# A change to a kernel

A Trainium2 kernel in raw Bass. Each change is traced through the code before it is run; then its result is given, and at the end why.

## The inputs

From the reference program:

~~~python
kernel_name = 'mk_adaln_ffn_d2_seqx_r4_14c0d7'
~~~

The reference program's inputs, by name, type and shape:

~~~text
x: float32 [8, 256, 256]
cond_8: float32 [8, 8]
L0_cond_W_base: float32 [256, 256]
L0_cond_b_base: float32 [256]
L0_cond_As: float32 [8, 16, 256]
L0_cond_Bs: float32 [8, 256, 16]
L0_ffn_ln_g: float32 [256]
L0_ffn_ln_b: float32 [256]
L0_ffn_aw1: float32 [256, 1024]
L0_ffn_ab1: float32 [1024]
L0_ffn_aw2: float32 [1024, 256]
L0_ffn_ab2: float32 [256]
L0_ffn_gate_w: float32 [256, 6]
L0_ffn_gate_b: float32 [6]
L0_ffn_ew1: float32 [6, 256, 512]
L0_ffn_eb1: float32 [6, 512]
L0_ffn_ew2: float32 [6, 512, 256]
L0_ffn_eb2: float32 [6, 256]
L0_ffn_gens: float32 [4, 256, 256]
L0_ffn_gc_w: float32 [512, 1]
L0_ffn_gc_b: float32 [1]
L1_cond_weight: float32 [8, 256, 256]
L1_cond_mask: float32 [256, 256]
L1_cond_bias: float32 [256]
L1_ffn_router_w: float32 [256, 14]
L1_ffn_rms_w: float32 [14, 256]
L1_ffn_w1: float32 [14, 256, 512]
L1_ffn_w2: float32 [14, 512, 256]
L1_ffn_rms_w_s: float32 [2, 256]
L1_ffn_w1_s: float32 [2, 256, 512]
L1_ffn_w2_s: float32 [2, 512, 256]
~~~

## The kernel

This version passes the check below. Parts that the changes do not touch are left out, as marked.

~~~python
import math
from contextlib import ExitStack
import concourse.bass as bass
import numpy as np
from concourse import mybir
F32 = mybir.dt.float32
I32 = mybir.dt.int32
U32 = mybir.dt.uint32
ALU = mybir.AluOpType
ACT = mybir.ActivationFunctionType
AX = mybir.AxisListType
RMAX = bass.bass_isa.ReduceOp.max
P = 128
B, TOK, D = 8, 256, 256
T = B * TOK
NT = T // P
PER_BATCH = TOK // P
KC = D // P
HID = 512
HC = HID // P
UNIT = KC * HID + HC * D
W2_AT = KC * HID
SLOTS = 16
TOPK = 2
BLK = 512
NBLK = T // BLK
GENS = 4
LANES = 16
TBLOCKS = D // LANES
WCHUNK = 1024
RWIDE = (NT * 7, NT * 14)
NWCHUNK = TBLOCKS * D // WCHUNK
GROUP = 4
NGROUPS = NT // GROUP
WARM_UP = 4
DENSE_BEFORE = (0, 2)
EXPERTS = (6, 14)
DENSE_SLOT = (8, 0)
EXPERT_SLOT = (10, 2)
def routed_tiles(n_experts):
    n = (TOPK * T + n_experts * (P - 1)) // P
    return n + n % 2
TILES = tuple(routed_tiles(e) for e in EXPERTS)
_Q = math.sqrt(177.0)
# ... lines 45 to 52 left out
CONSTS = {}
# ... lines 54 to 56 left out
NCONSTS = sum(n for _, n in CONSTS.values())
ROWS = {}
# ... lines 59 to 62 left out
NROWS = sum(n for _, n in ROWS.values())
COLS = {}
# ... lines 65 to 68 left out
NCOLS = sum(n for _, n in COLS.values())
class Step:
    def __init__(self, n, k, i=None):
        self.n, self.k, self.i = n, k, i
    def has(self, lag):
        return self.i is not None or 0 <= self.k - lag < self.n
    def tile(self, lag):
        return self.k - lag + (0 if self.i is None else self.i * 2)
    def slot(self, lag):
        return (self.k - lag) % 2
    def turn(self, lag):
        return (self.k - lag) // 2 + (0 if self.i is None else self.i)
def unrolled(n, lags, step):
    for k in range(n + lags):
        step(Step(n, k))
def pipeline(eng, n, lags, step):
    lead = lags + 2 + lags % 2
    for k in range(lead):
        step(Step(n, k))
    with eng.Fori(0, (n - lead) // 2) as i:
        for k in range(2):
            step(Step(n, lead + k, i))
    for k in range(n, n + lags):
        step(Step(n, k))
class Chain:
    def __init__(self, eng, sem, per):
        self.eng, self.sem, self.per = eng, sem, per
        self.base, self.k = 0, 0
    def start(self, item):
        self.base, self.k = item * self.per, 0
    def did(self, instruction):
        self.k += 1
        assert self.k <= self.per
        instruction.then_inc(self.sem, 1)
    def wait(self):
        self.eng.wait_ge(self.sem, self.base + self.k)
    def then(self, instruction):
        self.did(instruction)
        self.wait()
def after(eng, sem, step, lag, back, per=1):
    if step.i is None and step.k - lag - back < 0:
        return
    eng.wait_ge(sem, (step.tile(lag) - back + 1) * per)
def two_layers(nc, x_rows, x_cols, cond, lora, rows, cols, units0, units1, eb1, eb2, gens, gens_t,
               w1c, mask1c, consts, identity2, out):
    ctx = ExitStack()
    with ctx:
        def sb(name, shape, dt=F32):
            return ctx.enter_context(nc.sbuf_tensor(name, shape, dt))
        def sem(name):
            return ctx.enter_context(nc.semaphore(name))
        queue = [nc.dram_tensor(f"queue{l}", (TILES[l] * P, D), F32, kind="Internal").ap() for l in range(2)]
        answer = [nc.dram_tensor(f"answer{l}", (TILES[l] * P, D), F32, kind="Internal").ap() for l in range(2)]
        wbot_dram = nc.dram_tensor("wbot", (B, D, D), F32, kind="Internal").ap()
        units = sb("units", [P, SLOTS, UNIT])
        z_all = sb("z_all", [P, NT, D])
        znt = sb("znt", [P, KC, T])
        res = sb("res", [P, NT, D])
# ... lines 127 to 137 left out
        top = sb("top", [P, NT, 8])
        top_i = sb("top_i", [P, NT, 8], U32)
        gate_w8 = sb("gate_w8", [P, TOPK, NT])
        pos_i = sb("pos_i", [P, TOPK, NT], I32)
        table = sb("table", [P, 2, max(TILES)], I32)
        small = sb("small", [P, 32])
# ... lines 144 to 152 left out
        def cn(name):
            at, n = CONSTS[name]
            return con[:, at:at + n]
        ident, upper, ones, lane_mask, iota_e, iota_t = (
            cn(n) for n in ("ident", "upper", "ones", "lanes", "iota_e", "iota_t"))
        def r(name):
            at, n = ROWS[name]
            return row[:, at:at + n]
        def cl(name):
            at, n = COLS[name]
            return col[:, at:at + n]
# ... lines 164 to 168 left out
        def cut(at, n):
            return ring[:, at:at + n], at + n
# ... lines 171 to 186 left out
        at = 0
        q_row = z_all[:, NT - 2:NT, :]
        v, at = cut(at, 2 * D)
        q_col = v.rearrange("p (s k t) -> p s k t", s=2, k=KC)
# ... lines 191 to 198 left out
        def mats(slot):
            return units[:, slot, :].rearrange("p (g k c) -> p g k c", g=GENS, k=KC)
        A_, AT_, A2_, TR_, PU_, V_ = (mats(s) for s in range(6))
        weff = units[:, 6:8, :].rearrange("p s n -> p (s n)").rearrange("p (b k o) -> p b k o", b=B, k=KC)
        eb1_sb = units[:, 6:8, :].rearrange("p s n -> p (s n)")[:, 0:EXPERTS[0] * HID]
        eb2_sb = z_all[:, 0:EXPERTS[0], :].rearrange("p e d -> p (e d)")
        wbot = units[:, 14:16, :].rearrange("p s n -> p (s n)").rearrange("p (b k o) -> p b k o", b=B, k=KC)
        cond_w = [weff, wbot]
# ... lines 207 to 223 left out
        for l, (slot, at) in enumerate(((7, EXPERTS[0] * HID - UNIT), (15, 0))):
            scratch.append(units[:, slot, at:at + 6 * RWIDE[l]].rearrange("p (a n) -> p a n", a=6))
        picked = sb("picked", [P, NT, TOPK])
        small_e = sb("small_e", [P, 4, 16])
        ps = [ctx.enter_context(nc.psum_tensor(f"ps{i}", [P, 512], F32)) for i in range(8)]
# ... lines 229 to 236 left out
        s_rows = sem("rows_loaded")
        s_xt = [sem(f"x_cols_loaded{i}") for i in range(NGROUPS)]
        s_x = [sem(f"x_rows_loaded{i}") for i in range(NGROUPS)]
        s_unit1 = [sem(f"unit1_{i}_loaded") for i in range(SLOTS)]
        s_wc = sem("masked_weights_loaded")
# ... lines 242 to 249 left out
        s_norm = sem("norm_steps")
        s_allmax = sem("norm_maximum")
        s_scaled = sem("gens_scaled")
        s_prod = sem("exp_products")
        s_tr = sem("exp_transposes")
        s_poly = sem("exp_polynomial_steps")
        s_low = sem("exp_low_terms")
        s_trc = sem("exp_transposes_copied")
        s_sqp = sem("square_products")
        s_sqc = sem("square_copied")
        s_sqt = sem("square_transposes")
        s_sqtc = sem("square_transposes_copied")
        s_rp = sem("rotation_products")
        s_rc = sem("rotation_copied")
        s_kron = sem("kron_made")
        s_wmul = sem("chunk_masked")
        s_wmm = sem("chunk_product")
        s_wev = sem("chunk_copied")
        s_rms = sem("unit_scaled")
        class Layer:
            pass
        L = []
        for l in range(2):
            y = Layer()
            y.cond_mm = sem(f"cond_product{l}")
            y.stat = sem(f"row_steps{l}")
            y.sq = sem(f"squares_summed{l}")
            y.pow = sem(f"rstd_steps{l}")
            y.norm = sem(f"normalised{l}")
            y.zt = sem(f"z_transposed{l}")
            y.ztc = sem(f"z_transpose_copied{l}")
            y.lg = sem(f"logits_product{l}")
            y.lgc = sem(f"logits_copied{l}")
            y.route = sem(f"route_steps{l}")
            y.expd = sem(f"route_exp{l}")
            y.ranked = sem(f"ranks_copied{l}")
            y.rank = sem(f"rank_products{l}")
            y.scat = [sem(f"rows_scattered{l}_{i}") for i in range(2)]
            y.qload = [sem(f"queue_tile_loaded{l}_{i}") for i in range(2)]
            y.qt = sem(f"queue_transposed{l}")
            y.qtc = sem(f"queue_transpose_copied{l}")
            y.h = sem(f"hidden_product{l}")
            y.hb = sem(f"hidden_biased{l}")
            y.ha = sem(f"hidden_activated{l}")
            y.ht = sem(f"hidden_transposed{l}")
            y.htc = sem(f"hidden_transpose_copied{l}")
            y.o = sem(f"answer_product{l}")
            y.oc = sem(f"answer_copied{l}")
            y.ostore = [sem(f"answer_stored{l}_{i}") for i in range(2)]
            y.gather = [sem(f"answers_gathered{l}_{g}") for g in range(NGROUPS)]
            y.dh = sem(f"dense_hidden_product{l}")
            y.da = sem(f"dense_hidden_activated{l}")
            y.do = sem(f"dense_product{l}")
            y.doc = sem(f"dense_copied{l}")
            L.append(y)
        s_res = sem("residual_added")
        s_dabel = sem("dense_output_steps")
        s_mixa = sem("mix_first")
        s_mix = sem("mix_both")
        s_mt = sem("mix_transposed")
        s_mtc = sem("mix_transpose_copied")
        s_rot = sem("rotated")
        s_dot = sem("gate_dot")
        s_sig = sem("gate_made")
        s_less = sem("mix_less_dense")
        s_x1 = sem("x1_made")
        s_xtr = sem("x1_transposed")
        s_xtc = sem("x1_transpose_copied")
        s_fin = sem("final_steps")
        FINAL_STEPS = 2
        DABEL_STEPS = 3
        ROW_STEPS = (3, 1)
        POW_STEPS = (2, 3)
        ENTRY_LAG = (0, 4)
        ROUTE_STEPS = (32, 37)
        HID_LAG, HT_LAG, OUT_LAG, STORE_LAG = 2, 3, 4, 5
        BOTH_STEP = 7
        SCALE_AT = 5
        EARLY = EXPERTS[0]
        def all_scattered(eng, y):
            eng.wait_ge(y.scat[0], 16 * TOPK * EARLY)
            eng.wait_ge(y.scat[1], 16 * TOPK * (NT - EARLY))
        block = ctx.enter_context(nc.Block())
        @block.sync
        def _(sp):
            sp.dma_start(crep[:, :], cond).then_inc(s_cond, 16)
            sp.dma_start(setup[:, 0:4 * D], lora).then_inc(s_cond, 16)
            sp.dma_start(A_, gens).then_inc(s_gens, 16)
            sp.dma_start(row[:, :], rows).then_inc(s_rows, 16)
            def load_x(g):
                at = slice(g * GROUP, (g + 1) * GROUP)
                sp.dma_start(x_all_t[:, at, :, :].rearrange("p t k j -> p t (k j)"),
                             x_cols[at, :, :].rearrange("t p n -> p t n")).then_inc(s_xt[g], 16)
                sp.dma_start(res[:, at, :], x_rows.rearrange("(t p) d -> p t d", p=P)[:, at, :]).then_inc(s_x[g], 16)
            load_x(0)
            sp.dma_start(con[:, :], consts).then_inc(s_small, 16)
            sp.dma_start(col[:, :], cols).then_inc(s_small, 16)
            for g in range(1, NGROUPS):
                load_x(g)
            sp.dma_start(ident2, identity2).then_inc(s_id2, 16)
            sp.dma_start(AT_, gens_t).then_inc(s_gens_t, 16)
            for s in range(6):
                sp.dma_start(units[:, 8 + s, :], units0[s]).then_inc(s_units0, 16)
            def zero_queue(l):
                sp.dma_start(queue[l].rearrange("(n p) d -> p n d", p=P),
                             zeros.unsqueeze(1).broadcast_to([P, TILES[l], D])).then_inc(s_qzero[l], 16)
            sp.wait_ge(s_zero, 2)
            zero_queue(0)
            sp.wait_ge(L[0].cond_mm, NT)
            for s in range(6, 8):
                sp.dma_start(units[:, 8 + s, :], units0[s]).then_inc(s_units0, 16)
            sp.dma_start(eb1_sb, eb1).then_inc(s_eb, 16)
            zero_queue(1)
            sp.wait_ge(L[0].scat[0], 16 * TOPK * EARLY)
            sp.dma_start(eb2_sb, eb2).then_inc(s_eb, 16)
            def load_masked(q):
                if q == 0:
                    sp.wait_ge(s_rc, 2)
                at = slice(q * WCHUNK, (q + 1) * WCHUNK)
                sp.dma_start(wch[q], w1c[:, at]).then_inc(s_wc, 16)
                sp.dma_start(mch[q], mask1c[:, at]).then_inc(s_wc, 16)
            def routed(l):
                y = L[l]
                all_scattered(sp, y)
                def step(st):
                    if st.has(0):
                        s, t = st.slot(0), st.tile(0)
                        after(sp, y.qt, st, 0, 2)
                        sp.dma_start(q_row[:, s, :], queue[l][bass.ds(t * P, P), :]).then_inc(y.qload[s], 16)
                    if l == 0 and st.i is None and 2 <= st.k < 2 + NWCHUNK:
                        load_masked(st.k - 2)
                    if st.has(STORE_LAG):
                        s, t = st.slot(STORE_LAG), st.tile(STORE_LAG)
                        sp.wait_ge(y.oc, t + 1)
                        sp.dma_start(answer[l][bass.ds(t * P, P), :], q_out[:, s, :]).then_inc(y.ostore[s], 16)
                pipeline(sp, TILES[l], STORE_LAG, step)
            routed(0)
            tb = WCHUNK // D
            for q in range(NWCHUNK):
                sp.wait_ge(s_wev, 2 * q + 2)
                for b in range(B):
                    sp.dma_start(
                        wbot_dram[b].rearrange("(tb tl) o -> tl tb o", tl=LANES)[:, q * tb:(q + 1) * tb, :],
                        mch[q][b * LANES:(b + 1) * LANES, :].rearrange("p (tb o) -> p tb o", tb=tb)
                    ).then_inc(s_wst, 16)
            sp.wait_ge(L[0].o, TILES[0])
            sp.wait_ge(L[0].oc, TILES[0])
            sp.wait_ge(s_wst, 16 * B * NWCHUNK)
            sp.wait_ge(s_rc, 3)
            for s in range(8):
                sp.dma_start(units[:, s, :], units1[s]).then_inc(s_unit1[s], 16)
                if s == 1:
                    for b in range(B):
                        sp.dma_start(wbot[:, b, :, :], wbot_dram[b].rearrange("(k p) o -> p k o", p=P)).then_inc(s_wbot, 16)
            sp.wait_ge(L[0].do, NT)
            for s in (8, 9):
                sp.dma_start(units[:, s, :], units1[s]).then_inc(s_unit1[s], 16)
            sp.wait_ge(s_mix, NT)
            sp.wait_ge(s_x1, NT)
            sp.wait_ge(L[1].cond_mm, NT)
            for s in range(10, SLOTS):
                if s == SLOTS - 1:
                    sp.wait_ge(L[1].route, ROUTE_STEPS[1])
# ... lines 413 to 415 left out
            def store(st):
                if st.has(0):
                    s, t = st.slot(0), st.tile(0)
                    sp.wait_ge(s_fin, (t + 1) * FINAL_STEPS)
                    sp.dma_start(out_v[bass.ds(t, 1), :, :].rearrange("a p d -> (a p) d"),
                                 res[:, bass.ds(t, 1), :].rearrange("p a d -> p (a d)")).then_inc(s_out[s], 16)
            pipeline(sp, NT, 0, store)
            for s in range(2):
                sp.wait_ge(s_out[s], 16 * NT // 2)
        @block.gpsimd
        def _(pool):
            nc.gpsimd.memset(half[:, :], -0.5).then_inc(s_zero, 1)
            pool.wait_ge(s_zero, 2)
            def entry(l):
                y, q = L[l], ENTRY_LAG[l]
                powers = Chain(pool, y.pow, POW_STEPS[l])
                def step(st):
                    if l == 0 and st.k == 0:
                        pool.wait_ge(s_norm, 3)
                        nc.gpsimd.partition_all_reduce(small[:, 1:2], small[:, 0:1], P, RMAX).then_inc(s_allmax, 1)
                    if not st.has(q):
                        return
                    s, t = st.slot(q), st.tile(q)
                    powers.start(t)
                    pool.wait_ge(y.sq, t + 1)
                    after(pool, y.norm, st, q, 2)
                    powers.then(nc.gpsimd.tensor_scalar(var[:, s:s + 1], sq_sum[:, s:s + 1], 1.0 / D,
                                                        (1e-5, 1.1920929e-07)[l], ALU.mult, ALU.add))
                    powers.did(nc.gpsimd.tensor_tensor(rstd[:, s:s + 1], var[:, s:s + 1], half[:, :], ALU.pow))
                    if l == 1:
                        powers.wait()
                        powers.did(nc.gpsimd.tensor_tensor(inv[:, t:t + 1], var[:, s:s + 1], rstd[:, s:s + 1], ALU.mult))
                    if l == 0:
                        pool.wait_ge(s_x[t // GROUP], 16)
                        nc.gpsimd.tensor_tensor(res[:, t, :], c_row[:, s, :], res[:, t, :], ALU.add).then_inc(s_res, 1)
                unrolled(NT, q, step)
            def low_terms():
                pool.wait_ge(s_id2, 16)
                pool.wait_ge(s_poly, 3 * GENS)
                low = Chain(pool, s_low, 3 * GENS)
                for g in range(GENS):
                    a, a2 = (v[:, g, :, :].rearrange("p k c -> p (k c)") for v in (A_, A2_))
                    low.did(nc.gpsimd.tensor_scalar(y2_a2, a2, Y2, None, ALU.mult))
                    low.then(nc.gpsimd.tensor_tensor(a, a, ident2, ALU.add))
                    low.then(nc.gpsimd.tensor_tensor(a, a, y2_a2, ALU.add))
            def scatter(l):
                y = L[l]
                pool.wait_ge(y.route, ROUTE_STEPS[l])
                pool.wait_ge(y.norm, NT)
                pool.wait_ge(s_qzero[l], 16)
                for t in range(NT):
                    for k in range(TOPK):
                        nc.gpsimd.indirect_dma_start(
                            queue[l], bass.IndirectOffsetOnAxis(pos_i[:, k, t:t + 1].bitcast(U32), 0),
                            z_all[:, t, :], None).then_inc(y.scat[t >= EARLY], 16)
            def mask_weights():
                pool.wait_ge(s_rc, 2)
                nc.gpsimd.tensor_tensor(kron.rearrange("p (b t) -> p b t", t=LANES),
                                        lane_mask.unsqueeze(1).broadcast_to([P, B, LANES]),
                                        crep[:, :].unsqueeze(2).broadcast_to([P, B, LANES]), ALU.mult).then_inc(s_kron, 1)
                pool.wait_ge(s_wc, 32 * NWCHUNK)
                for q in range(NWCHUNK):
                    nc.gpsimd.tensor_tensor(wch[q], wch[q], mch[q], ALU.mult).then_inc(s_wmul, 1)
            def gather(l):
                y = L[l]
                for s in range(2):
                    pool.wait_ge(y.ostore[s], 16 * TILES[l] // 2)
                if l == 0:
                    pool.wait_ge(y.oc, TILES[0])
                if l == 1:
                    all_scattered(pool, y)
                for t in range(NT):
                    for k in range(TOPK):
                        to = z_all[:, t, :] if k == 0 else second[:, t, :]
                        nc.gpsimd.indirect_dma_start(
                            to, None, answer[l],
                            bass.IndirectOffsetOnAxis(pos_i[:, k, t:t + 1].bitcast(U32), 0)).then_inc(y.gather[t // GROUP], 16)
            entry(0)
            low_terms()
            scatter(0)
            mask_weights()
            gather(0)
            entry(1)
            scatter(1)
            gather(1)
        @block.scalar
        def _(act):
            def entry(l):
                y, q = L[l], ENTRY_LAG[l]
                def step(st):
                    if st.has(q + 3):
                        t = st.tile(q + 3)
                        act.wait_ge(y.zt, t + 1)
                        nc.scalar.copy(znt[:, :, t * P:(t + 1) * P],
                                       ps[(6, 5)[l]][:, 0:D].rearrange("p (k j) -> p k j", k=KC)).then_inc(y.ztc, 1)
                    if l == 1 and st.has(3):
                        s, t = st.slot(3), st.tile(3)
                        act.wait_ge(s_xtr, t + 1)
                        after(act, y.cond_mm, st, 3, 2)
                        nc.scalar.copy(x_t[:, s, :, :].rearrange("p k t -> p (k t)"), ps[2][:, 0:D]).then_inc(s_xtc, 1)
                    if st.has(q):
                        s, t = st.slot(q), st.tile(q)
                        act.wait_ge(y.stat, t * ROW_STEPS[l] + (2, 1)[l])
                        after(act, y.pow, st, q, 2, POW_STEPS[l])
                        after(act, y.sq, st, q, 1)
                        if l == 0:
                            nc.scalar.activation(act_junk, c_row[:, s, :], ACT.Square, bias=neg_mean[:, s:s + 1],
                                                 accum_out=sq_sum[:, s:s + 1]).then_inc(y.sq, 1)
                        else:
                            nc.scalar.activation(act_junk, c_row[:, s, :], ACT.Square,
                                                 accum_out=sq_sum[:, s:s + 1]).then_inc(y.sq, 1)
                    if l == 1 and st.has(0):
                        s, t = st.slot(0), st.tile(0)
                        act.wait_ge(s_mt, t + 1)
                        after(act, s_rot, st, 0, 2)
                        nc.scalar.copy(m_col[:, s, :, :].rearrange("p k t -> p (k t)"), ps[0][:, 0:D]).then_inc(s_mtc, 1)
                    if l == 1 and st.has(1):
                        s, t = st.slot(1), st.tile(1)
                        act.wait_ge(s_dot, t + 1)
                        after(act, s_x1, st, 1, 2)
                        nc.scalar.activation(gate[:, s:s + 1], rot_dot[:, s:s + 1], ACT.Sigmoid,
                                             bias=abel_dot[:, t:t + 1]).then_inc(s_sig, 1)
                    g, turned = divmod(st.k - SCALE_AT, 2)
                    if l == 0 and 0 <= g < GENS:
                        act.wait_ge(s_norm, 8)
                        if turned:
                            act.wait_ge(s_gens_t, 16)
                        w = (A_, AT_)[turned][:, g, :, :].rearrange("p k c -> p (k c)")
                        nc.scalar.activation(w, w, ACT.Identity, scale=small_i[:, 3:4].bitcast(F32)).then_inc(s_scaled, 1)
                if l == 1:
                    act.wait_ge(L[0].do, NT)
                    act.wait_ge(s_dabel, NT * DABEL_STEPS)
                unrolled(NT, q + 3, step)
            def route_exp(l):
                y = L[l]
                act.wait_ge(y.route, 3)
                e2 = scratch[l][:, 2, 0:NT]
                nc.scalar.activation(e2, e2, ACT.Exp).then_inc(y.expd, 1)
                if l == 1:
                    e = scratch[l][:, 1, 0:NT * EXPERTS[1]]
                    nc.scalar.activation(e, e, ACT.Exp).then_inc(y.expd, 1)
            def ranks(l):
                y = L[l]
                act.wait_ge(y.rank, 2)
                for a, bank in ((4, 7), (5, 6)):
                    n = NT * EXPERTS[l]
                    nc.scalar.copy(scratch[l][:, a, 0:n], ps[bank][:, 0:n]).then_inc(y.ranked, 1)
# ... lines 563 to 575 left out
            def routed(l):
                y = L[l]
                def step(st):
                    if st.has(HID_LAG):
                        s, t = st.slot(HID_LAG), st.tile(HID_LAG)
                        if l == 0:
                            act.wait_ge(y.hb, t + 1)
                            nc.scalar.activation(q_hid[:, s, :], q_hid[:, s, :], ACT.Gelu).then_inc(y.ha, 1)
                        else:
                            act.wait_ge(y.h, t + 1)
                            after(act, y.ht, st, HID_LAG, 2)
                            nc.scalar.activation(q_hid[:, s, :], ps[2 + s][:, :], ACT.Silu).then_inc(y.ha, 1)
                    if l == 0 and st.has(HT_LAG):
                        s, t = st.slot(HT_LAG), st.tile(HT_LAG)
# ... lines 590 to 592 left out
                    if l == 0 and st.has(0):
                        s, t = st.slot(0), st.tile(0)
# ... lines 595 to 600 left out
            def dense(l, blocks, after_routed, between=None):
# ... lines 602 to 605 left out
                def one(i):
                    for c in range(2 * HC):
                        if between and c == 4:
                            between(l)
                        act.wait_ge(y.dh, 2 * HC * i + c + 1)
                        if l == 0:
                            nc.scalar.activation(hid_col[:, c, :], ps[2 + c % 4][:, :], ACT.Gelu,
                                                 bias=ab1[:, c:c + 1]).then_inc(y.da, 1)
                        else:
                            nc.scalar.activation(hid_col[:, c, :], ps[2 + c % 4][:, :], ACT.Silu).then_inc(y.da, 1)
                if len(blocks) == 1:
                    one(blocks[0])
                else:
                    with act.Fori(blocks[0], blocks[-1] + 1) as i:
                        one(i)
# ... lines 621 to 633 left out
        def _(dve):
            V = nc.vector
# ... lines 636 to 653 left out
            def entry(l):
                y, q = L[l], ENTRY_LAG[l]
                stat = Chain(dve, y.stat, ROW_STEPS[l])
                E = EXPERTS[l]
                def step(st):
                    if st.has(q + 2):
                        s, t = st.slot(q + 2), st.tile(q + 2)
                        dve.wait_ge(y.pow, t * POW_STEPS[l] + 2)
                        dve.wait_ge(y.stat, (t + 1) * ROW_STEPS[l])
                        if l == 0:
                            V.scalar_tensor_tensor(z_all[:, t, :], g_row[:, s, :], rstd[:, s:s + 1], r("ln_b"),
                                                   ALU.mult, ALU.add).then_inc(y.norm, 1)
                        else:
                            V.tensor_scalar(z_all[:, t, :], c_row[:, s, :], rstd[:, s:s + 1], None, ALU.mult
                                            ).then_inc(y.norm, 1)
                    if st.has(q + 4):
                        s, t = st.slot(q + 4), st.tile(q + 4)
                        dve.wait_ge(y.lg, t + 1)
                        if l == 0:
                            V.tensor_tensor(logits[:, t, 0:E], ps[7][:, 0:E], r("gate_b")[:, 0:E], ALU.add).then_inc(y.lgc, 1)
                        else:
                            dve.wait_ge(y.pow, (t + 1) * POW_STEPS[1])
                            V.tensor_scalar(logits[:, t, 0:E], ps[6][:, 0:E], inv[:, t:t + 1], None, ALU.mult).then_inc(y.lgc, 1)
                    if l == 1 and st.has(2):
                        s, t = st.slot(2), st.tile(2)
                        dve.wait_ge(s_sig, t + 1)
                        dve.wait_ge(s_less, t + 1)
                        V.scalar_tensor_tensor(res[:, t, :], less[:, s, :], gate[:, s:s + 1], res[:, t, :],
                                               ALU.mult, ALU.add).then_inc(s_x1, 1)
                    if st.has(q):
                        s, t = st.slot(q), st.tile(q)
                        stat.start(t)
                        dve.wait_ge(y.cond_mm, t + 1)
                        after(dve, y.sq, st, q, 2)
                        after(dve, y.norm, st, q, 2)
                        if l == 0:
                            after(dve, s_res, st, q, 2)
                            stat.then(V.scalar_tensor_tensor(c_row[:, s, :], ps[t % 4][:, 0:D], 1.0, r("b_base"),
                                                             ALU.mult, ALU.add, accum_out=row_sum[:, s:s + 1]))
                            stat.then(V.tensor_scalar(neg_mean[:, s:s + 1], row_sum[:, s:s + 1], -1.0 / D, None, ALU.mult))
                            stat.did(V.scalar_tensor_tensor(g_row[:, s, :], c_row[:, s, :], neg_mean[:, s:s + 1], r("ln_g"),
                                                            ALU.add, ALU.mult))
                        else:
                            stat.did(V.tensor_tensor(c_row[:, s, :], ps[3 + s][:, 0:D], r("bias1"), ALU.add))
                    if l == 0 and st.k == SCALE_AT - 2:
                        scaling()
                    if l == 1 and st.has(1):
                        s, t = st.slot(1), st.tile(1)
                        dve.wait_ge(s_rot, t + 1)
                        after(dve, s_sig, st, 1, 2)
                        after(dve, s_dot, st, 1, 1)
                        V.scalar_tensor_tensor(dve_junk, ps[(1, 7)[s]][:, 0:D], 1.0, r("gate_nonabel"),
                                               ALU.mult, ALU.mult, accum_out=rot_dot[:, s:s + 1]).then_inc(s_dot, 1)
                        after(dve, s_x1, st, 1, 2)
                        V.tensor_tensor(less[:, s, :], ps[(1, 7)[s]][:, 0:D], abel[:, t, :], ALU.subtract).then_inc(s_less, 1)
                unrolled(NT, q + 4, step)
            def route(l):
# ... lines 711 to 713 left out
                def te(v):
                    return v.rearrange("p (t e) -> p t e", e=E)
                def et(v):
                    return v.rearrange("p (e t) -> p e t", t=NT)
                both, tot = (scratch[l][:, a, 0:NT * E] for a in range(2))
                first, other = (onehot[:, k, 0:NT * E] for k in range(TOPK))
                cum = scratch[l][:, 3, 0:NT * E]
                e2, den, w_a, w_b = (scratch[l][:, 2, a * NT:(a + 1) * NT] for a in range(4))
                dve.wait_ge(y.lgc, NT)
                wide = 8 if l == 0 else 16
                for t in range(NT):
                    i = V.max(top[:, t, :], logits[:, t, 0:wide])
# ... lines 726 to 731 left out
                ch.then(V.tensor_tensor(e2.unsqueeze(2), top[:, :, 1:2], top[:, :, 0:1], ALU.subtract))
                ch.then(V.tensor_copy(picked[:, :, :], top_i[:, :, 0:TOPK]))
                for k, v in enumerate((first, other)):
                    ch.did(V.tensor_tensor(te(v), iota_e[:, 0:E].unsqueeze(1).broadcast_to([P, NT, E]),
# ... lines 736 to 740 left out
            def queues(l, begun):
# ... lines 742 to 744 left out
                if l == 0:
                    ch.then(V.tensor_scalar(den, e2, 1.0, None, ALU.add))
                    ch.then(V.reciprocal(gate_w8[:, 0, :], den))
                    ch.then(V.tensor_tensor(gate_w8[:, 1, :], e2, gate_w8[:, 0, :], ALU.mult))
                else:
                    ch.then(V.tensor_reduce(den, te(tot), AX.X, ALU.add))
                    ch.then(V.reciprocal(w_a, den))
# ... lines 752 to 774 left out
                for k, v in enumerate((first, other)):
                    ch.then(V.tensor_tensor(te(v), te(v), te(tot), ALU.mult))
                    ch.then(V.tensor_reduce(cum[:, k * NT:(k + 1) * NT], te(v), AX.X, ALU.add))
                    ch.then(V.tensor_copy(pos_i[:, k, :], cum[:, k * NT:(k + 1) * NT]))
                at_or_before = scratch[l][:, 0:3, :].rearrange("p a n -> p (a n)")[:, 0:NQ * E].rearrange("p (q e) -> p q e", e=E)
                ch.then(V.tensor_tensor(at_or_before, iota_t[:, 0:NQ].unsqueeze(2).broadcast_to([P, NQ, E]),
# ... lines 781 to 787 left out
            def norms(half):
                dve.wait_ge(s_gens, 16)
                n = GENS // 2
                V.tensor_reduce(small[:, 4 + half * n * KC:4 + (half + 1) * n * KC],
                                A_[:, half * n:(half + 1) * n].rearrange("p g k c -> p (g k) c"), AX.X, ALU.add,
                                apply_absolute_value=True).then_inc(s_norm, 1)
            def largest_norm():
                dve.wait_ge(s_norm, 2)
                V.tensor_reduce(small[:, 0:1], small[:, 4:4 + GENS * KC], AX.X, ALU.max).then_inc(s_norm, 1)
            def scaling():
                dve.wait_ge(s_allmax, 1)
                n = Chain(dve, s_norm, 16)
                n.start(0)
                n.k = 3
                n.then(V.tensor_scalar(small_i[:, 0:1], small[:, 1:2].bitcast(I32), 23, None, ALU.logical_shift_right))
                n.then(V.tensor_scalar(small_i[:, 1:2], small_i[:, 0:1], -126.0, 1.0, ALU.add, ALU.max))
                n.then(V.tensor_scalar(small_i[:, 1:2], small_i[:, 1:2], 100.0, None, ALU.min))
                n.then(V.tensor_scalar(small_i[:, 2:3], small_i[:, 1:2], -1.0, 127.0, ALU.mult, ALU.add))
                n.then(V.tensor_scalar(small_i[:, 3:4], small_i[:, 2:3], 23, None, ALU.logical_shift_left))
# ... lines 807 to 810 left out
                def m(v, g):
                    return v[:, g, :, :].rearrange("p k c -> p (k c)")
                def stt(o, a, c, b):
                    return V.scalar_tensor_tensor(o, a, c, b, ALU.mult, ALU.add)
# ... lines 815 to 843 left out
            def masked_weights():
                for q in range(NWCHUNK):
                    for a in range(2):
                        dve.wait_ge(s_wmm, 2 * q + a + 1)
                        V.tensor_copy(mch[q][:, a * 512:(a + 1) * 512], ps[2 * q + a][:, :]).then_inc(s_wev, 1)
            def routed(l):
                y = L[l]
                if l == 0:
                    dve.wait_ge(s_eb, 32)
                def step(st):
                    if l == 0 and st.has(HID_LAG):
                        s, t = st.slot(HID_LAG), st.tile(HID_LAG)
                        at = dve.value_load(table[0:1, 1, bass.ds(t, 1)], min_val=0, max_val=(EXPERTS[0] - 1) * D)
                        dve.wait_ge(y.h, t + 1)
                        after(dve, y.ht, st, HID_LAG, 2)
                        V.tensor_tensor(q_hid[:, s, :], ps[2 + s][:, :], eb1_sb[:, bass.ds(at * 2, HID)], ALU.add).then_inc(y.hb, 1)
                    if l == 1 and st.has(HT_LAG):
                        s, t = st.slot(HT_LAG), st.tile(HT_LAG)
                        dve.wait_ge(y.ht, t + 1)
                        after(dve, y.o, st, HT_LAG, 2)
                        V.tensor_copy(q_hidc[:, s, :, :].rearrange("p c t -> p (c t)"), ps[4 + s][:, :]).then_inc(y.htc, 1)
                    if l == 1 and st.has(0):
                        s, t = st.slot(0), st.tile(0)
                        dve.wait_ge(y.qt, t + 1)
                        after(dve, y.h, st, 0, 2)
                        V.tensor_copy(q_col[:, s, :, :].rearrange("p k t -> p (k t)"), ps[s][:, 0:D]).then_inc(y.qtc, 1)
                    if st.has(OUT_LAG):
                        s, t = st.slot(OUT_LAG), st.tile(OUT_LAG)
                        if l == 0:
                            at = dve.value_load(table[0:1, 1, bass.ds(t, 1)], min_val=0, max_val=(EXPERTS[0] - 1) * D)
                        dve.wait_ge(y.o, t + 1)
                        if st.i is not None or st.k - OUT_LAG >= 2:
                            dve.wait_ge(y.ostore[s], 16 * st.turn(OUT_LAG))
                        if l == 0:
                            V.tensor_tensor(q_out[:, s, :], ps[6 + s][:, 0:D], eb2_sb[:, bass.ds(at, D)], ALU.add).then_inc(y.oc, 1)
                        else:
                            V.tensor_copy(q_out[:, s, :], ps[6 + s][:, 0:D]).then_inc(y.oc, 1)
                pipeline(dve, TILES[l], STORE_LAG, step)
            def rotation():
                dve.wait_ge(s_rp, 3)
                V.tensor_copy(rot[:, :, :].rearrange("p k c -> p (k c)"), ps[7][:, :]).then_inc(s_rc, 1)
            def scale_unit(u):
                dve.wait_ge(s_unit1[u], 16)
                for k in range(KC):
                    w = units[:, u, k * HID:(k + 1) * HID]
                    V.tensor_scalar(w, w, rms[:, u, k:k + 1], None, ALU.mult).then_inc(s_rms, 1)
            def add_dense(t):
                dve.wait_ge(L[1].do, t + 1)
                V.tensor_tensor(res[:, t, :], ps[6 + t % 2][:, 0:D], res[:, t, :], ALU.add).then_inc(L[1].doc, 1)
            def mix(t):
                dve.wait_ge(L[0].gather[t // GROUP], 16 * TOPK * GROUP)
                V.tensor_scalar(z_all[:, t, :], z_all[:, t, :], gate_w8[:, 0, t:t + 1], None, ALU.mult).then_inc(s_mixa, 1)
                dve.wait_ge(s_mixa, t + 1)
                V.scalar_tensor_tensor(z_all[:, t, :], second[:, t, :], gate_w8[:, 1, t:t + 1], z_all[:, t, :],
                                       ALU.mult, ALU.add).then_inc(s_mix, 1)
            def dense(l, blocks, scaled):
                y = L[l]
                if blocks[0] == 0:
                    dve.sem_inc(y.doc, 1)
                    dabel = Chain(dve, s_dabel, DABEL_STEPS)
                    if l == 0:
                        dve.wait_ge(s_res, NT)
                for i in blocks:
                    for u in scaled[i - blocks[0]]:
                        scale_unit(u)
                    for t in range(4 * i, 4 * i + 4):
                        if l == 1:
                            add_dense(t)
                            continue
                        dve.wait_ge(y.do, t + 1)
                        V.tensor_tensor(abel[:, t, :], ps[6 + t % 2][:, 0:D], r("ab2"), ALU.add).then_inc(y.doc, 1)
                        dve.wait_ge(y.doc, t + 2)
                        dabel.start(t)
                        dabel.then(V.scalar_tensor_tensor(dense_junk, abel[:, t, :], 1.0, r("gate_abel"),
                                                          ALU.mult, ALU.mult, accum_out=abel_dot[:, t:t + 1]))
                        dabel.did(V.tensor_scalar(abel_dot[:, t:t + 1], abel_dot[:, t:t + 1], r("gate_c")[:, 0:1], None, ALU.add))
                        dabel.did(V.tensor_tensor(res[:, t, :], abel[:, t, :], res[:, t, :], ALU.add))
                        if i >= NBLK // 2:
                            for m in range(2 * (t - NT // 2), 2 * (t - NT // 2) + 2):
                                mix(m)
            def final(tiles):
                fin = Chain(dve, s_fin, FINAL_STEPS)
                for t in tiles:
                    fin.start(t)
                    dve.wait_ge(L[1].gather[t // GROUP], 16 * TOPK * GROUP)
                    dve.wait_ge(L[1].doc, t + 2)
                    fin.then(V.scalar_tensor_tensor(res[:, t, :], z_all[:, t, :], gate_w8[:, 0, t:t + 1],
                                                    res[:, t, :], ALU.mult, ALU.add))
                    fin.did(V.scalar_tensor_tensor(res[:, t, :], second[:, t, :], gate_w8[:, 1, t:t + 1],
                                                   res[:, t, :], ALU.mult, ALU.add))
            prepare()
            largest_norm()
            entry(0)
            exponentials(route(0))
            routed(0)
            rotation()
            masked_weights()
            dense(0, range(NBLK), [(2 * i, 2 * i + 1) for i in range(NBLK)])
            entry(1)
            queues(1, route(1))
            dense(1, range(DENSE_BEFORE[1]), [(8, 9, 10, 11), (12, 13, 14, 15)])
            routed(1)
            for i in range(DENSE_BEFORE[1], NBLK - 1):
                dense(1, [i], [()])
            final(range(0, NT - GROUP))
            for t in range(NT - GROUP, NT):
                add_dense(t)
                final([t])
        @block.tensor
        def _(pe):
            mm = nc.tensor.matmul
            def transpose(to, block):
                return nc.tensor.transpose(to, block, ident)
            def keep_awake(n):
                for _ in range(n):
                    mm(ps[4][:, 0:D], zeros[:, 0:P], zeros, start=True, stop=True)
            def layer0_weights():
                pe.wait_ge(s_zero, 2)
                keep_awake(WARM_UP)
                pe.wait_ge(s_cond, 32)
                for b in range(B):
                    pe.wait_ge(s_bsw, b + 1)
                    if b >= 4:
                        pe.wait_ge(s_weff, b - 3)
                    for k in range(KC):
                        i = mm(ps[b % 4][:, k * D:(k + 1) * D], asT[:, k * P:(k + 1) * P], bsw[:, b, :], start=True, stop=True)
                    i.then_inc(s_weffmm, 1)
            def transpose2(bank, rows2, done):
                for k in range(KC):
                    i = transpose(bank[:, k * P:(k + 1) * P], rows2[:, k * P:(k + 1) * P])
                i.then_inc(done, 1)
            def entry(l):
                y, q = L[l], ENTRY_LAG[l]
                E = EXPERTS[l]
                def step(st):
                    if st.has(q + 4):
                        t = st.tile(q + 4)
                        pe.wait_ge(y.ztc, t + 1)
                        after(pe, y.lgc, st, q + 4, 1)
                        for k in range(KC):
                            i = mm(ps[(7, 6)[l]][:, 0:E], znt[:, k, t * P:(t + 1) * P], router[l][:, k, :],
                                   start=(k == 0), stop=(k == KC - 1))
                        i.then_inc(y.lg, 1)
                    if st.has(q + 3):
                        t = st.tile(q + 3)
                        pe.wait_ge(y.norm, t + 1)
                        after(pe, y.ztc, st, q + 3, 1)
                        transpose2(ps[(6, 5)[l]], z_all[:, t, :], y.zt)
                    if st.has(q):
                        s, t = st.slot(q), st.tile(q)
                        if l == 0:
                            pe.wait_ge(s_xt[t // GROUP], 16)
                            pe.wait_ge(s_weff, B)
                            after(pe, y.stat, st, q, 4, ROW_STEPS[l])
                            bank = ps[t % 4]
                        else:
                            pe.wait_ge(s_xtc, t + 1)
                            after(pe, y.stat, st, q, 2, ROW_STEPS[l])
                            bank = ps[3 + s]
                        for k in range(KC):
                            lhs = x_all_t[:, t, k, :] if l == 0 else x_t[:, s, k, :]
                            i = mm(bank[:, 0:D], lhs, cond_w[l][:, t // PER_BATCH, k, :], start=(k == 0), stop=(k == KC - 1))
                        i.then_inc(y.cond_mm, 1)
                    if l == 0:
                        keep_awake(1)
                    if l == 1 and st.has(3):
                        t = st.tile(3)
                        pe.wait_ge(s_x1, t + 1)
                        after(pe, s_xtc, st, 3, 1)
                        transpose2(ps[2], res[:, t, :], s_xtr)
                    if l == 1 and st.has(1):
                        s, t = st.slot(1), st.tile(1)
                        pe.wait_ge(s_mtc, t + 1)
                        after(pe, s_less, st, 1, 2)
                        for k in range(KC):
                            i = mm(ps[(1, 7)[s]][:, 0:D], m_col[:, s, k, :], rot[:, k, :], start=(k == 0), stop=(k == KC - 1))
                        i.then_inc(s_rot, 1)
                    if l == 1 and st.has(0):
                        t = st.tile(0)
                        pe.wait_ge(s_mix, t + 1)
                        after(pe, s_mtc, st, 0, 1)
                        transpose2(ps[0], z_all[:, t, :], s_mt)
                unrolled(NT, q + 4, step)
            def rank(l):
                y, n = L[l], NT * EXPERTS[l]
                pe.wait_ge(y.route, BOTH_STEP)
                pe.wait_ge(y.lgc, NT)
                both = scratch[l][:, 0, 0:n]
                mm(ps[6][:, 0:n], upper, both, start=True, stop=True).then_inc(y.rank, 1)
                mm(ps[7][:, 0:n], ones, both, start=True, stop=True).then_inc(y.rank, 1)
            def product(bank, xt, y):
                for mc in range(KC):
                    for k in range(KC):
                        i = mm(bank[:, mc * D:(mc + 1) * D], xt[:, k, mc * P:(mc + 1) * P], y[:, k, :],
                               start=(k == 0), stop=(k == KC - 1))
                return i
            def turned(bank, x):
                for k in range(KC):
                    for mc in range(KC):
                        i = transpose(bank[:, k * D + mc * P:k * D + (mc + 1) * P], x[:, mc, k * P:(k + 1) * P])
                return i
# ... lines 1045 to 1079 left out
            def masked_weights():
                pe.wait_ge(s_kron, 1)
                pe.wait_ge(L[0].oc, TILES[0])
                product(ps[7], PU_[:, 0], PU_[:, 1]).then_inc(s_rp, 1)
                for q in range(NWCHUNK):
                    pe.wait_ge(s_wmul, q + 1)
                    for a in range(2):
                        if q == NWCHUNK - 1 and a == 1:
                            pe.wait_ge(s_rc, 3)
                        mm(ps[2 * q + a][:, :], kron, wch[q][:, a * 512:(a + 1) * 512], start=True, stop=True
                           ).then_inc(s_wmm, 1)
                pe.wait_ge(s_wev, 2 * NWCHUNK)
            def routed(l):
                y = L[l]
                top_at = (EXPERT_SLOT[l] + EXPERTS[l] - 1) * UNIT
                def unit_of(t):
                    return pe.value_load(table[0:1, 0, bass.ds(t, 1)], min_val=EXPERT_SLOT[l] * UNIT, max_val=top_at)
                def step(st):
                    if st.has(HID_LAG):
                        s, t = st.slot(HID_LAG), st.tile(HID_LAG)
                        at = unit_of(t)
                        pe.wait_ge(y.qtc, t + 1)
                        after(pe, y.hb if l == 0 else y.ha, st, HID_LAG, 2)
                        for k in range(KC):
                            i = mm(ps[2 + s][:, :], q_col[:, s, k, :], flat[:, bass.ds(at + k * HID, HID)],
                                   start=(k == 0), stop=(k == KC - 1))
                        i.then_inc(y.h, 1)
                    if st.has(HT_LAG):
                        s, t = st.slot(HT_LAG), st.tile(HT_LAG)
# ... lines 1109 to 1113 left out
                    if st.has(0):
                        s, t = st.slot(0), st.tile(0)
# ... lines 1116 to 1118 left out
                    if st.has(OUT_LAG):
                        s, t = st.slot(OUT_LAG), st.tile(OUT_LAG)
# ... lines 1121 to 1125 left out
                        for c in range(HC):
                            i = mm(ps[6 + s][:, 0:D], q_hidc[:, s, c, :], flat[:, bass.ds(at + W2_AT + c * D, D)],
                                   start=(c == 0), stop=(c == HC - 1))
                        i.then_inc(y.o, 1)
                if l == 0:
                    pe.wait_ge(s_units0, 128)
                else:
                    pe.wait_ge(s_rms, SLOTS * KC)
                pipeline(pe, TILES[l], STORE_LAG, step)
                pe.wait_ge(y.oc, TILES[l])
            def dense(l, blocks, between=None):
# ... lines 1137 to 1140 left out
                def one(i):
                    for c in range(2 * HC):
# ... lines 1143 to 1147 left out
                        for k in range(KC):
                            at = k * HID + (c % HC) * P
                            m = mm(ps[2 + c % 4][:, :], units[:, u, at:at + P], znt[:, k, bass.ds(i * BLK, BLK)],
                                   start=(k == 0), stop=(k == KC - 1))
                        m.then_inc(y.dh, 1)
# ... lines 1153 to 1163 left out
                if len(blocks) == 1:
                    one(blocks[0])
                else:
                    with pe.Fori(blocks[0], blocks[-1] + 1) as i:
                        one(i)
# ... lines 1169 to 1184 left out
def constants():
    parts = {"ident": np.eye(P), "upper": np.triu(np.ones((P, P)), 1), "ones": 1.0,
             "lanes": np.arange(P)[:, None] % LANES == np.arange(LANES)[None, :],
             "iota_e": np.arange(16), "iota_t": np.arange(max(TILES))}
    c = np.zeros((P, NCONSTS), np.float32)
    for name, v in parts.items():
        at, n = CONSTS[name]
        c[:, at:at + n] = v
    identity2 = np.zeros((P, KC, D), np.float32)
    for k in range(KC):
        identity2[:, k, k * P:(k + 1) * P] = np.eye(P)
    return c, identity2.reshape(P, KC * D)
def kernel(**inputs):
# ... lines 1198 to 1200 left out
    def chunks(m):
        return m.reshape(-1, P, m.shape[1]).transpose(1, 0, 2).reshape(P, -1)
    def unit(w1, w2):
        return np.concatenate([chunks(w1), chunks(w2)], axis=1)
# ... lines 1205 to 1224 left out
    arrays = {
# ... lines 1226 to 1239 left out
        "mask1c": np.tile(a["L1_cond_mask"].T.reshape(TBLOCKS, LANES, D).transpose(1, 0, 2).reshape(LANES, -1), (B, 1)),
# ... lines 1241 to 1245 left out
    for name, v in arrays.items():
        feeds[f"in_{name}"] = np.ascontiguousarray(v)
        args.append(nc.dram_tensor(f"in_{name}", v.shape, F32, kind="ExternalInput").ap())
    out = nc.dram_tensor("out_rows", (T, D), F32, kind="ExternalOutput").ap()
# ... lines 1250 to 1253 left out
~~~

## The check

Each version is built for the chip and then run in the instruction-level simulator with its race detector on. The run must end, and the outputs must be finite and agree with the reference within bounds. A version can fail by a data race, a semaphore race, a deadlock, NaN or inf, wrong values, a read of memory that it has not written, or a refusal by the build. The simulator fills memory that was never written with NaN and refuses most reads of bytes that still belong to an earlier tile.

## Change 1, to the kernel above

~~~diff
--- before.py
+++ after.py
@@ -465,6 +465,10 @@
                 pool.wait_ge(s_qzero[l], 16)
                 for t in range(NT):
                     for k in range(TOPK):
+                        n = t * TOPK + k
+                        if n >= 2:
+                            b = (n - 2) // TOPK
+                            pool.wait_ge(y.scat[b >= EARLY], 16 * (n - 1 - (TOPK * EARLY if b >= EARLY else 0)))
                         nc.gpsimd.indirect_dma_start(
                             queue[l], bass.IndirectOffsetOnAxis(pos_i[:, k, t:t + 1].bitcast(U32), 0),
                             z_all[:, t, :], None).then_inc(y.scat[t >= EARLY], 16)
@@ -486,6 +490,10 @@
                     all_scattered(pool, y)
                 for t in range(NT):
                     for k in range(TOPK):
+                        n = t * TOPK + k
+                        if n >= 2:
+                            b = (n - 2) // TOPK // GROUP
+                            pool.wait_ge(y.gather[b], 16 * (n - 1 - TOPK * GROUP * b))
                         to = z_all[:, t, :] if k == 0 else second[:, t, :]
                         nc.gpsimd.indirect_dma_start(
                             to, None, answer[l],
~~~

### Trace

1. The diff, hunk by hunk.
   - Hunk 1, `scatter(l)`: before each indirect DMA, from the third on, the Pool queue gains a wait on `y.scat[0]` or `y.scat[1]`. The DMAs, `queue[l]`, `z_all` and `pos_i` are unchanged.
   - Hunk 2, `gather(l)`: the same kind of wait on `y.gather[b]`. `answer[l]`, `z_all` and `second` keep their accesses.
   - `n` and `b` are Python integers at build time. No buffer, bank or shape is new.

2. Constants: T = 8*256 = 2048, NT = 16, TOPK = 2, EARLY = EXPERTS[0] = 6, GROUP = 4, NGROUPS = 4. Each loop issues 32 DMAs, n = 0..31. `scat[0]` collects tiles 0..5, twelve DMAs, total 192. `scat[1]` collects tiles 6..15, twenty DMAs, total 320. Each `gather[g]` collects eight DMAs, total 128.

3. Can a new wait ask for more than has been issued?
   - Scatter n = 2: b = 0, `scat[0] >= 16`; DMAs 0 and 1 are issued, 32 in all.
   - Scatter n = 12: b = 5, `scat[0] >= 176`; twelve issued, 192.
   - Scatter n = 13: b = 5, `scat[0] >= 192`, the whole total.
   - Scatter n = 14: b = 6, `scat[1] >= 16*(13-12)` = 16; DMAs 12 and 13 are issued.
   - Scatter n = 31: b = 14, `scat[1] >= 16*(30-12)` = 288; DMAs 12..30 are issued, 304.
   - Every target is covered by DMAs earlier on the same queue, and those DMAs wait for nothing later. The scatter waits cannot hang.

4. Gather by the same count.
   - n = 2: `gather[0] >= 16`, 32 issued.
   - n = 8: b = 0, `gather[0] >= 112`, 128 issued.
   - n = 9: b = 0, `gather[0] >= 128`, the total.
   - n = 10: b = 1, `gather[1] >= 16*(9-8)` = 16; DMAs 8 and 9 are issued.
   - n = 31: b = 14//4 = 3, `gather[3] >= 16*(30-24)` = 96; DMAs 24..30 are issued, 112.
   - No target exceeds what has been issued, and the index b stays within 0..3.

5. Which increments can satisfy the wait at scatter n = 2? The intent is that DMA n-2 is done. DMA 0 and DMA 1 both carry `.then_inc(y.scat[t >= EARLY], 16)` with t = 0, so both feed `scat[0]`. Nothing waits between them: `if n >= 2:` leaves n = 1 without a wait. Both are in flight when Pool reaches `pool.wait_ge(y.scat[0], 16)`.

6. Does one queue order the two completions? The Trainium skill's DMA page says that a completion of 16 is made of separate increments from up to 16 engines that finish independently, and that when two DMAs in flight share a semaphore, a wait at the earlier one's count can pass on the later one's early increments. It also says nothing orders DMAs across the 16 engines. The value 16 may thus be, say, 9 from DMA 0 and 7 from DMA 1. That is a wait different increments can meet, and issue order on Pool does not close it.

7. Does a later trip repair it? At n = 3 the wait is `scat[0] >= 32`, with DMAs 0..2 issued, 48 possible: again one DMA beyond the target is in flight. A middle trip, n = 20: b = 9, `scat[1] >= 16*(19-12)` = 112 with DMAs 12..19 issued, 128 possible. Same form. Only n = 13 in the scatter, and n = 9, 17 and 25 in the gather, wait for a full total. The gather has the fault too: n = 2 with DMAs 0 and 1 both on `gather[0]`.

8. How do the older waits on these semaphores stand? `all_scattered` waits for 16*12 and 16*20, the totals; SP waits for `16 * TOPK * EARLY`, a total; `mix` and `final` wait for `16 * TOPK * GROUP`, a total. A total can be met in only one way, so those stay sound. `qload[s]` and `ostore[s]` are split over two slots with a wait before a slot is reused. The new waits are the printed ones that take an intermediate count with several DMAs outstanding.

9. Is data damaged? Nothing reads or writes bytes on the strength of the new waits: they only throttle issue. The consumers still wait for totals. Values, memory reads and operand legality are therefore unaffected, and extra delay on Pool only postpones later Pool work. The left-out parts of `route`, `queues` and `step` do not alter the printed Pool sequence.

10. Weighing. Hang, out-of-bounds index and wrong data close by steps 3, 4 and 9. What remains is the intermediate-count wait, present on every schedule from layer 0's scatter at n = 2, the first place met. The check includes semaphore races, so the forecast is a semaphore race there; the residual doubt is whether the detector treats DMAs of one Pool queue as ordered.

Verdict before the run: it fails with a semaphore race (chance of passing: 11 in 100).

### Result

The version failed with a semaphore race.

~~~text
SemaphoreRace: Pool (I-529) waits for semaphore $176 rows_scattered0_0 >= 16, which can be met by Pool (I-523) (incremented it to 16) and also by Pool (I-526) (incremented it to 32): on hardware the wait may pass after either.
~~~

## Trying a fix

Steps 5 to 7 found this fault: I-523 and I-526 are scatter DMAs 0 and 1, both in flight on `rows_scattered0_0` at the >= 16 wait. A repair must make every throttle wait count all increments issued; `gather` needs the same.

~~~diff
--- before.py
+++ after.py
@@ -467,7 +467,7 @@
                     for k in range(TOPK):
                         n = t * TOPK + k
-                        if n >= 2:
+                        if n >= 2 and k == 0:
                             b = (n - 2) // TOPK
-                            pool.wait_ge(y.scat[b >= EARLY], 16 * (n - 1 - (TOPK * EARLY if b >= EARLY else 0)))
+                            pool.wait_ge(y.scat[b >= EARLY], 16 * (n - (TOPK * EARLY if b >= EARLY else 0)))
                         nc.gpsimd.indirect_dma_start(
                             queue[l], bass.IndirectOffsetOnAxis(pos_i[:, k, t:t + 1].bitcast(U32), 0),
@@ -492,7 +492,7 @@
                     for k in range(TOPK):
                         n = t * TOPK + k
-                        if n >= 2:
+                        if n >= 2 and k == 0:
                             b = (n - 2) // TOPK // GROUP
-                            pool.wait_ge(y.gather[b], 16 * (n - 1 - TOPK * GROUP * b))
+                            pool.wait_ge(y.gather[b], 16 * (n - TOPK * GROUP * b))
                         to = z_all[:, t, :] if k == 0 else second[:, t, :]
                         nc.gpsimd.indirect_dma_start(
~~~

Each even n now waits for everything issued on its semaphore: 32 at n = 2, 192 at n = 12, 32 on `scat[1]` at n = 14, 128 on `gather[0]` at n = 8. Later increments are issued after the wait, so none can stand in. DMA n-2 is still finished before n, and at most two remain in flight. The new risk is a wrong count at a semaphore boundary; the totals match, so a pass is expected. Chance of passing: 94 in 100.

The patched version passed the check.

The run confirms that both loops build and pass in the simulator; the patched version was not run on a chip. The patch cures the fault in `scatter` and `gather`, though neither hunk was tested alone. It adds more order than needed: an even n also waits for DMA n-1, giving up that overlap. "Each even n" is too wide: `if n >= 2 and k == 0:` leaves n = 0 without a wait. "A repair must" is too strict: an uncounted increment that is ordered after the counted ones does no harm.

## Why change 1 failed

An increment that a wait does not count is safe when it is ordered after the wait, or after the increments that the wait counts. Here it was ordered after neither. That rule is the checker's, and the Trainium skill's DMA page describes the same hazard for two DMAs in flight on one semaphore. Before the change, the printed waits on these semaphores took full totals.

On a chip the wait could pass early, but only issue pacing rests on it. The failing version's consumers still wait for totals, so by the code no data would be harmed; not run on a chip.

The trace in hindsight. The forecast was right. Step 5 decided it, and step 6 supplied the independent engine increments. Recounted and correct: scatter targets 16, 176, 192, 16 and 288 in step 3 and 112 in step 7, and gather targets 16, 112, 128, 16 and 96 in step 4. The full totals at n = 13 and at n = 9, 17 and 25 also hold. The result settles the doubt in step 10: one Pool queue does not order the two completions for the detector. The gather fault named in step 7 was not reported by the failing run; the patched version does not have it, since its wait before each pair from the second on counts all that was issued on that `y.gather[b]`.

To carry over. When a wait is added to limit DMAs in flight, count the DMAs on that semaphore that are not ordered after the wait: if their sum exceeds the target and those beyond it are not ordered after the increments that the wait counts, different completions can meet it. Two cures are to wait for the full issued count before each batch, or to give each in-flight slot its own semaphore; the latter does not make a DMA wait for the one in the other slot.
